# A change to a kernel

A Trainium2 kernel in raw Bass for eight cores. Each change is traced through the code before it is run; then its result is given, and at the end why.

## The inputs

From the reference program:

~~~python
kernel_name = 'mk_decoder_preln_d1_seqx_r8_63e151'
~~~

The reference program's inputs, by name, type and shape, before any split over the cores:

~~~text
x: float32 [4, 256, 256]
itok_BxS_13_99985: int32 [4, 256]
ctx_2048: float32 [4, 256, 256]
L0_attn_Wq: float32 [256, 512]
L0_attn_Wk: float32 [256, 128]
L0_attn_Wv: float32 [256, 128]
L0_attn_Wo: float32 [512, 256]
L0_attn_lambda_q1: float32 [16]
L0_attn_lambda_k1: float32 [16]
L0_attn_lambda_q2: float32 [16]
L0_attn_lambda_k2: float32 [16]
L0_attn_gn_w: float32 [512]
L0_attn_gn_b: float32 [512]
L0_ffn_router_w: float32 [8, 256]
L0_ffn_gate_w: float32 [8, 256, 176]
L0_ffn_up_w: float32 [8, 256, 176]
L0_ffn_down_w: float32 [8, 176, 256]
L0_ffn_s_gate_w: float32 [256, 352]
L0_ffn_s_gate_b: float32 [352]
L0_ffn_s_up_w: float32 [256, 352]
L0_ffn_s_up_b: float32 [352]
L0_ffn_s_down_w: float32 [352, 256]
L0_ffn_s_down_b: float32 [256]
~~~

## The kernel

This version passes the check below. Parts that the changes do not touch are left out, as marked.

~~~python
from contextlib import ExitStack
import numpy as np
import concourse.bass as bass
from concourse import mybir
F32 = mybir.dt.float32
F32R = mybir.dt.float32r
BF16 = mybir.dt.bfloat16
I32 = mybir.dt.int32
U32 = mybir.dt.uint32
ALU = mybir.AluOpType
ACT = mybir.ActivationFunctionType
AX_X = mybir.AxisListType.X
NCORES = 8
P = 128
NB, T, D = 4, 256, 256
NT, ND = T // P, D // P
H, KV, DH = 16, 4, 16
REP = H // KV
VW = 2 * DH
QC, KC = H * VW, KV * VW
NG = KV
NU = 2 * NG
LAMBDA_INIT = 0.2
EPS = 1e-5
E1, VOCAB = 4, 12500
E2, INNER = 8, 176
SI = 2 * INNER
HID = E2 * INNER + SI
NCH = (HID + P - 1) // P
LAST = HID - (NCH - 1) * P
MASKED = -1.0e30
C_ID, C_BLK, C_MASK = 0, P, 2 * P
C_COS, C_SIN = 3 * P, 3 * P + NT * DH
C_IOTA = C_SIN + NT * DH
C_OWN0, C_OWN1 = C_IOTA + E2, C_IOTA + E2 + 1
C_EPS, C_HALF, C_PLUS_HALF = C_OWN1 + 1, C_OWN1 + 2, C_OWN1 + 3
C_SIGN = C_PLUS_HALF + 1
NCONST = C_SIGN + 2
S_GNW, S_GNB, S_LAM, NSMALL = 0, NG, 2 * NG, 2 * NG + 4 * DH
QA = REP * VW
QB = QC - QA
HGROUPS = [(11, 3), (0, 4), (4, 4), (8, 3)]
NSPLIT = len(HGROUPS) - 1
def build(nc, a, out):
    ctx = ExitStack()
    with ctx:
        def sb(name, shape, dt=F32):
            return ctx.enter_context(nc.sbuf_tensor(name, shape, dt))
        def sem(name):
            return ctx.enter_context(nc.semaphore(name))
        wo = sb("wo", [P, NG, D + 1])
        ct = sb("ct", [P, ND, E1, D + 1])
        row_sum = sb("row_sum", [P, 1 + NG + ND * E1])
        sgu = sb("sgu", [P, ND, SI + E2 + SI])
        gu = sb("gu", [P, E2, ND, 2 * INNER])
        dn = sb("dn", [P, NCH, D])
        bias_in, bias = sb("bias_in", [3, 2, 2 * SI]), sb("bias", [1, D])
        const = sb("const", [P, NCONST])
        small = sb("small", [P, NSMALL])
        ident = const[:, C_ID:C_ID + P]
        ident_r = sb("ident_r", [P, P], F32R)
        ident_b = sb("ident_b", [P, P], BF16)
# ... lines 63 to 70 left out
        nmax = sb("nmax", [P, 2, NT, REP])
        sums, inv = sb("sums", [P, 2, NT, 2, REP]), sb("inv", [P, 2, NT, 2, REP])
        ratio = sb("ratio", [P, 2, NT, REP])
        ao = sb("ao", [P, NG, T])
        own_part = sb("own_part", [P, NG, NT, P])
        own = sb("own", [P, NG, P])
        y = sb("y", [P, NG, P])
        gstat, gmv = sb("gstat", [P, NG, 6]), sb("gmv", [P, NG, 2])
        gtmp = sb("gtmp", [P, 4, NG])
        x_own = sb("x_own", [P, D + 1])
        tok = sb("tok", [P, P], I32)
        reached, routed, half_routed = sb("reached", [P, E1 - 1, P]), sb("routed", [P, E1, P]), sb("half_routed", [P, E1, P])
        xb = sb("xb", [P, 2, D + 1])
        stat_b, mv_b, rstd_b = sb("stat_b", [P, 2, 6]), sb("mv_b", [P, 2, 2]), sb("rstd_b", [P, 2])
        half_b, half_sq = sb("half_b", [P, 2]), sb("half_sq", [P, 2])
        xc = sb("xc", [P, 2, D])
        xnt = sb("xnt", [P, 2, ND, P], F32R)
        std, std_parts, std_rows = sb("std", [P, 1]), sb("std_parts", [P, 3], F32R), sb("std_rows", [3, P], F32R)
        bias_rows = sb("bias_rows", [3, 2 * SI], F32R)
        rt = sb("rt", [P, 8, 8])
        top_i = sb("top_i", [P, 8], U32)
        comb = sb("comb", [P, E2])
        result = sb("result", [P, D])
        passed = sb("passed", [P, 64])
        with ExitStack() as attention:
            def sb_a(name, shape, dt=F32):
                return attention.enter_context(nc.sbuf_tensor(name, shape, dt))
            qt, kt = sb_a("qt", [P, H, T], F32R), sb_a("kt", [P, 2, KV, T], F32R)
            stack_q = sb_a("stack_q", [P, NT, H, 2, 4, DH], F32R)
            stack_k = sb_a("stack_k", [P, NT, KV, 2, 4, DH], F32R)
            x_in, xt, wqkv = sb_a("x_in", [P, NT, D]), sb_a("xt", [P, ND, T]), sb_a("wqkv", [P, ND, QC + 2 * KC])
            table = sb_a("table", [P, 2, NT, KC])
            rope, qk = sb_a("rope", [P, 2, NT, QC + KC]), sb_a("qk", [P, NT, QC + KC])
            probs = sb_a("probs", [P, 2, 2, REP * (T + P)])
            scale_t, diff_t = sb_a("scale_t", [P, NT, REP, P]), sb_a("diff_t", [P, 3, REP * P])
            v = sb_a("v", [P, NT, KC])
        n_whole = HGROUPS[NSPLIT][1]
        w_shape = ("gu", [P, E2, ND, 2 * INNER]), ("sgu", [P, ND, SI + E2 + SI]), ("dn", [P, NCH - n_whole, D])
        (gu_hi, sgu_hi, dn_hi), (gu_lo, sgu_lo, dn_lo) = (
            [sb(name + k, shape, F32R) for name, shape in w_shape] for k in ("_hi", "_lo"))
        gate_t, gate_a, hid = sb("gate_t", [P, HID]), sb("gate_a", [P, HID]), sb("hid", [P, HID])
        ht, ht_whole = sb("ht", [P, 2, NCH - n_whole, P], F32R), sb("ht_whole", [P, n_whole, P])
        xm = gate_t[:, 0:ND * E1 * P].rearrange("p (c e t) -> p c e t", c=ND, e=E1)
        hm = gate_a[:, 0:ND * E1 * P].rearrange("p (c e t) -> p c e t", c=ND, e=E1)
        z_tanh, z_sq, zh = (hid[:, k * D:(k + 1) * D] for k in range(3))
        bank = ctx.enter_context(nc.psum_tensor("bank", [P, 8, 512], F32))
        s_x, s_const, s_wk, s_wq, s_wv, s_small, s_own, s_tok = (
            sem("s_" + n) for n in ("x", "const", "wk", "wq", "wv", "small", "own", "tok"))
        s_wo, s_ctx, s_sgu, s_gu, s_dn, s_bias, s_out = (
            sem("s_" + n) for n in ("wo", "ctx", "sgu", "gu", "dn", "bias", "out"))
        f_ready, z_ready, c_ready = sem("f_ready"), sem("z_ready"), sem("c_ready")
        lam_sum, lam_exp, gn_ready = sem("lam_sum"), sem("lam_exp"), sem("gn_ready")
        a_aggr, a_var, a_rstd, a_xc, a_xt_mm, a_xt0, a_xt1 = (
            sem("a_" + n) for n in ("aggr", "var", "rstd", "xc", "xt_mm", "xt0", "xt1"))
        a_table, a_proj, a_v_mm, a_v, a_mul, a_rot, a_rot_b, a_hi, a_lo = (
            sem("a_" + n) for n in ("table", "proj", "v_mm", "v", "mul", "rot", "rot_b", "hi", "lo"))
        a_tk, a_kt0, a_kt1, a_tq, a_qt0, a_qt1 = (sem("a_" + n) for n in ("tk", "kt0", "kt1", "tq", "qt0", "qt1"))
        a_s, a_max, a_exp, a_inv, a_ratio, a_diff, a_scale = (
            [sem("a_%s%d" % (n, t)) for t in range(NT)] for n in ("s", "max", "exp", "inv", "ratio", "diff", "scale"))
        a_part, a_last, a_heads, a_tr, a_pv, a_ao = sem("a_part"), sem("a_last"), sem("a_heads"), sem("a_tr"), sem("a_pv"), sem("a_ao")
        a_ev, a_ev_late = [sem("a_ev%d" % k) for k in range(3)], sem("a_ev_late")
        t_reached, t_routed = sem("t_reached"), sem("t_routed")
        (g_part, g_read, g_half, g_own, g_agg, g_off, g_mean, g_dev, g_mm, g_eps, g_var, g_cen, g_y, g_y_last,
         g_wo) = (
            sem("g_" + n) for n in ("part", "read", "half", "own", "agg", "off", "mean", "dev", "mm", "eps", "var", "cen",
                                    "y", "y_last", "wo"))
        b_x, b_aggr, b_var, b_rstd, b_std, b_xc, b_tr, b_xm, b_xt, b_z, b_act, b_h, b_htr, b_hm, b_y = (
            sem("b_" + n) for n in ("x", "aggr", "var", "rstd", "std", "xc", "tr", "xm", "xt", "z", "act", "h", "htr", "hm",
                                    "y"))
        b_str, b_row, b_up, b_neg, b_re, b_tanh, b_hid, b_ctr, b_ct, b_down, b_out = (
            sem("b_" + n) for n in ("str", "row", "up", "neg", "re", "tanh", "hid", "ctr", "ct", "down", "out"))
        w_hi, w_lo_dve, w_lo_pool, b_xl, b_cl, b_route, b_shared, b_bias_hi, b_bias, w_mean = (
            sem(n) for n in ("w_hi", "w_lo_dve", "w_lo_pool", "b_xl", "b_cl", "b_route", "b_shared", "b_bias_hi", "b_bias", "w_mean"))
        dve_done, pool_done = sem("dve_done"), sem("pool_done")
        S_1, S_0 = (0, 2), 4
        T_BANK, LATE_BANK, O_BANK = (5, 6), (0, 2), 7
        XT_BANK, K_BANK, QA_BANK, QB_BANK, V_BANK, KT_BANK = (0, 1), 2, 3, (5, 6), 7, (1, 2)
        DEV_BANK, G_BANK, WO_BANK, WARM_BANK = (4, 6), (1, 3), 0, 2
        XM_BANK, Z_BANK, HM_BANK, Y_BANK, XN_BANK, STD_BANK = 4, (5, 6), (4, 7), 3, 5, 6
        SG_BANK, SU_BANK, EX_BANK, HT_BANK, DN_BANK = 5, 4, (6, 0, 1, 2, 4, 5, 6, 0), (3, 1, 2, 3), 7
        ROUTER, SHARED_UP = slice(0, E2), slice(E2, E2 + SI)
        def query_bank(g, t):
            return ((4, 3), T_BANK, T_BANK, (O_BANK, O_BANK))[g][t]
        def columns(n):
            return slice(E2 * INNER, HID) if n == 0 else slice((n - 1) * INNER, n * INNER)
        def width(t):
            return T if t == 1 else P
        def prob(u, t):
            c = slice(0, REP * T) if t == 1 else slice(REP * T, REP * (T + P))
            return probs[:, (u // 2) % 2, u % 2, c].rearrange("p (h s) -> p h s", h=REP)
        def score(u, t):
            o = bank[:, S_1[u % 2]:S_1[u % 2] + 2, :] if t == 1 else bank[:, S_0:S_0 + 1, :]
            return o.rearrange("p b (h s) -> p (b h) s", s=width(t))
        def parts(j, t):
            if j == 0:
                dst, src, places = stack_k[:, t, :, :, :, :], qk[:, t, QC:], (slice(0, 2), 2)
            else:
                hs, cols = (slice(0, REP), slice(0, QA)) if j == 1 else (slice(REP, H), slice(QA, QC))
                dst, src, places = stack_q[:, t, hs, :, :, :], qk[:, t, cols], (slice(0, 4, 2), 1)
            dst = dst.rearrange("p g l v d -> p (g l) v d")
            return src.rearrange("p (m d) -> p m d", d=DH), dst[:, :, places[0], :], dst[:, :, places[1], :]
        W_SHARED, W_EXPERT, W_DOWN = 0, ND, ND + E2
        def piece(i):
            if i < W_EXPERT:
                return sgu[:, i, :], sgu_hi[:, i, :], sgu_lo[:, i, :]
            if i < W_DOWN:
                e = i - W_EXPERT
                return gu[:, e, :, :], gu_hi[:, e, :, :], gu_lo[:, e, :, :]
            c0, n = HGROUPS[i - W_DOWN]
            o = slice(at(i - W_DOWN), at(i - W_DOWN) + n)
            return dn[:, c0:c0 + n, :], dn_hi[:, o, :], dn_lo[:, o, :]
        def at(j):
            return sum(n for _, n in HGROUPS[:j])
        DVE_PIECES = (2, 3, 8)
        def low_piece(engine, i):
            w, hi, lo = piece(i)
            return engine.tensor_tensor(lo, w, hi.bitcast(F32), ALU.subtract)
        BLOCKS = ((1, 0), (1, 1), (0, 0))
        HALVES = (slice(0, NG - 1), slice(NG - 1, NG))
        ORDER = (2, 0, 1)
        def transposed_bank(g, k):
            c = 3 * g + ORDER.index(k)
            return T_BANK[c % 2] if c < 3 * (NG - 1) else (S_0, *T_BANK)[ORDER.index(k)]
        PAIRS = (slice(0, REP // 2), slice(REP // 2, REP))
        def head_bank(g, k, h):
            if g == NG - 1 and k != ORDER[0] and h >= PAIRS[1].start:
                return LATE_BANK[ORDER.index(k) - 1]
            return transposed_bank(g, k)
        def evacuated(g, k):
            if g == NG - 2 and k == ORDER[1]:
                return a_ev_late, 1
            return a_ev[k], g + 1 - (g == NG - 1 and k == ORDER[1])
        def pair_evacuated(k, j):
            return a_ev[k], evacuated(NG - 1, k)[1] + j
        def pair_columns(j):
            return slice(PAIRS[j].start * P, PAIRS[j].stop * P)
        def pair_transposed(k, j):
            return 3 * (NG - 1) + 1 + 2 * j + ORDER.index(k)
        block = ctx.enter_context(nc.Block())
        @block.sync
        def _(sp):
            sp.dma_start(x_in[:, :, :], a["x"]).then_inc(s_x, 16)
            sp.dma_start(const[:, :], a["consts"]).then_inc(s_const, 16)
            sp.dma_start(wqkv[:, :, QC:QC + KC], a["wqkv"][:, :, QC:QC + KC]).then_inc(s_wk, 16)
            sp.dma_start(wqkv[:, :, 0:QC], a["wqkv"][:, :, 0:QC]).then_inc(s_wq, 16)
# ... lines 216 to 221 left out
            sp.dma_start(bias_in[:, :, :], a["bias_in"]).then_inc(s_bias, 16)
            sp.dma_start(bias[:, :], a["bias"]).then_inc(s_bias, 16)
            sp.dma_start(sgu[:, :, :], a["sgu"]).then_inc(s_sgu, 16)
            for e in range(0, E2, 2):
# ... lines 226 to 233 left out
        def _(pool):
# ... lines 235 to 240 left out
            pool.wait_ge(a_aggr, NT)
            pool.tensor_tensor(var_a[:, :], mv_a[:, :, 1], eps.to_broadcast([P, NT]), ALU.add).then_inc(a_var, 1)
            pool.wait_ge(a_var, 1)
            pool.tensor_tensor(rstd_a[:, :], var_a[:, :], minus_half.to_broadcast([P, NT]), ALU.pow
# ... lines 245 to 256 left out
            pool.tensor_scalar(gn[:, :, :], small[:, 0:2 * NG].rearrange("p (k g) -> p k g", k=2),
                               1.0 - LAMBDA_INIT, None, ALU.mult).then_inc(gn_ready, 1)
            pool.tensor_tensor(centre[:, :], ident, const[:, C_BLK:C_BLK + P], ALU.subtract).then_inc(gn_ready, 1)
            for t in range(NT):
                pool.wait_ge(a_mul, t + 1)
                pool.tensor_tensor(qk[:, t, QA:QC], rope[:, 0, t, QA:QC], rope[:, 1, t, QA:QC], ALU.add
                                   ).then_inc(a_rot_b, 1)
            def scale(g, t):
                pool.wait_ge(a_inv[t], g + 1)
                if g > 0:
                    pool.wait_ge(a_tr, 3 * g if t == 1 else 3 * g - 2)
                whole = slice(0, REP),
                for hs in (slice(h, h + 1) for h in range(REP)) if g == NG - 1 and t == 1 else whole:
                    n = hs.stop - hs.start
                    pool.tensor_tensor(scale_t[:, t, hs, :], ident.unsqueeze(1).to_broadcast([P, n, P]),
                                       inv[:, g % 2, t, 0, hs].unsqueeze(2).to_broadcast([P, n, P]), ALU.mult
                                       ).then_inc(a_scale[t], 1)
            def difference(g):
                first, second = prob(2 * g, 0), prob(2 * g + 1, 0)
                pool.wait_ge(a_ratio[0], g + 1)
                pool.tensor_tensor(second, second, ratio[:, g % 2, 0, :].unsqueeze(2).to_broadcast([P, REP, P]), ALU.mult
                                   ).then_inc(a_part, 1)
                pool.wait_ge(a_part, g + 1)
                pool.tensor_tensor(first, first, second, ALU.add).then_inc(a_diff[0], 1)
            def own_tokens(g):
                pool.wait_ge(a_ao, g + 1)
                for t, col in ((0, C_OWN0), (1, C_OWN1)):
                    pool.tensor_tensor(own_part[:, g, t, :], ao[:, g, t * P:(t + 1) * P],
                                       const[:, col:col + 1].to_broadcast([P, P]), ALU.mult).then_inc(g_part, 1)
                pool.wait_ge(g_part, 2 * g + 2)
                pool.tensor_tensor(own[:, g, :], own_part[:, g, 0, :], own_part[:, g, 1, :], ALU.add).then_inc(g_own, 1)
            scale(0, 0)
            difference(0)
            for g in range(NG):
                scale(g, 1)
                if g > 0:
                    own_tokens(g - 1)
                if g == NG - 2:
                    pool.wait_ge(t_reached, E1 + 1)
                    pool.tensor_tensor(routed[:, 1:E1 - 1, :], reached[:, 0:E1 - 2, :], reached[:, 1:, :], ALU.subtract
                                       ).then_inc(t_routed, 1)
                    pool.wait_ge(t_routed, 1)
                    pool.tensor_tensor(half_routed[:, :, :].rearrange("p e t -> p (e t)"), routed[:, :, :].rearrange("p e t -> p (e t)"),
                                       const[:, C_PLUS_HALF:C_PLUS_HALF + 1].to_broadcast([P, E1 * P]), ALU.mult
                                       ).then_inc(t_routed, 1)
                if g + 1 < NG:
                    scale(g + 1, 0)
                if g + 2 < NG:
                    difference(g + 1)
            def low(i):
                pool.wait_ge(w_hi, i + 1)
                low_piece(pool, i).then_inc(w_lo_pool, 1)
            low(0)
            for k, gs in enumerate(HALVES):
                pool.wait_ge(g_eps, k + 1)
                pool.tensor_tensor(gtmp[:, 3, gs], gtmp[:, 2, gs], minus_half.to_broadcast([P, gs.stop - gs.start]),
                                   ALU.pow).then_inc(g_var, 1)
            low(1)
            for k in range(2):
                pool.wait_ge(b_aggr, k + 1)
                pool.tensor_tensor(var_b[:, k:k + 1], mv_b[:, k, 1:2], eps, ALU.add).then_inc(b_var, 1)
                pool.wait_ge(b_var, k + 1)
                pool.tensor_tensor(rstd_b[:, k:k + 1], var_b[:, k:k + 1], minus_half, ALU.pow).then_inc(b_rstd, 1)
                pool.wait_ge(b_rstd, k + 1)
                if k == 1:
                    pool.tensor_tensor(std[:, :], var_b[:, k:k + 1], rstd_b[:, k:k + 1], ALU.mult).then_inc(b_std, 1)
                    pool.wait_ge(b_std, 1)
                    pool.tensor_tensor(std_parts[:, 0:2], std[:, :].to_broadcast([P, 2]), const[:, C_SIGN:C_SIGN + 2],
                                       ALU.mult).then_inc(b_std, 1)
                    pool.wait_ge(b_std, 2)
                    pool.tensor_tensor(std_parts[:, 2:3], std[:, :], std_parts[:, 0:1].bitcast(F32), ALU.subtract
                                       ).then_inc(b_std, 1)
                pool.tensor_scalar(half_b[:, k:k + 1], rstd_b[:, k:k + 1], 0.5, None, ALU.mult).then_inc(pool_done, 1)
                pool.wait_ge(pool_done, 2 * k + 1)
                pool.tensor_tensor(half_sq[:, k:k + 1], half_b[:, k:k + 1], rstd_b[:, k:k + 1], ALU.mult
                                   ).then_inc(pool_done, 1)
                if k == 0:
                    pool.wait_ge(b_bias_hi, 1)
                    pool.tensor_tensor(bias_rows[:, :], bias_rows[:, :].bitcast(F32), bias_in[:, 1, :], ALU.subtract
                                       ).then_inc(b_bias, 1)
                for i in ((4, 5, 6), (7, 9, *range(W_DOWN, W_DOWN + NSPLIT)))[k]:
                    low(i)
        @block.scalar
        def _(act):
            act.preload_act_table(ACT.Exp)
            act.wait_ge(a_xt_mm, 1)
            act.activation(xt[:, :, 0:P], bank[:, XT_BANK[0], 0:D].rearrange("p (c t) -> p c t", c=ND), ACT.Copy
                           ).then_inc(a_xt0, 1)
            act.wait_ge(lam_sum, 1)
            act.activation(lam[:, 2:4], lam[:, 0:2], ACT.Exp).then_inc(lam_exp, 1)
            def high(j):
                act.wait_ge(a_rot if j < 2 else a_rot_b, j % 2 + 1)
                for t in range(NT) if j < 2 else (j - 2,):
                    src, hi, lo = parts(min(j, 2), t)
                    n = src.shape[1]
                    ins = act.activation(hi, src.unsqueeze(2).to_broadcast([P, n, 2, DH]), ACT.Copy)
                ins.then_inc(a_hi, 1)
            def keys(t):
                act.wait_ge(a_tk, t + 1)
                act.wait_ge(z_ready, 3)
                for l in range(t, 2):
                    r = slice(64 * l, 64 * l + 64)
                    ins = act.activation(kt[r, l, :, t * P:(t + 1) * P],
                                         bank[r, KT_BANK[t], :].rearrange("p (g s) -> p g s", g=KV), ACT.Copy)
                ins.then_inc(a_kt0, 1)
            def queries(g):
                act.wait_ge(a_tq, NT * g + 1)
                act.activation(qt[:, REP * g:REP * (g + 1), 0:P],
                               bank[:, query_bank(g, 0), :].rearrange("p (h s) -> p h s", h=REP), ACT.Copy,
                               scale=DH ** -0.5).then_inc(a_qt0, 1)
            def values():
                act.wait_ge(a_v_mm, 1)
                act.wait_ge(a_rstd, 1)
                for t in range(NT):
                    ins = act.activation(v[:, t, :], bank[:, V_BANK, t * KC:(t + 1) * KC], ACT.Copy,
                                         scale=rstd_a[:, t:t + 1])
                ins.then_inc(a_v, 1)
            def exps(u, t):
                g, l = u // 2, u % 2
                act.wait_ge(a_max[t], u + 1)
                if g >= 2:
                    act.wait_ge(a_tr, 3 * (g - 2) + 3)
                for h in range(REP):
                    ins = act.activation(prob(u, t)[:, h, :], score(u, t)[:, h, :], ACT.Exp,
                                         bias=nmax[:, u % 2, t, h:h + 1], accum_out=sums[:, g % 2, t, l, h:h + 1])
                ins.then_inc(a_exp[t], 1)
            def evacuate(g, k):
                act.wait_ge(a_tr, 3 * g + ORDER.index(k) + 1)
                act.activation(diff_t[:, k, :], bank[:, transposed_bank(g, k), :], ACT.Copy).then_inc(a_ev[k], 1)
            def take_pair(j):
                cols = pair_columns(j)
                act.wait_ge(a_tr, pair_transposed(ORDER[1], j))
                act.activation(diff_t[:, ORDER[1], cols], bank[:, head_bank(NG - 1, ORDER[1], PAIRS[j].start), cols],
                               ACT.Copy).then_inc(a_ev[ORDER[1]], 1)
            def outputs(g):
                act.wait_ge(a_pv, g + 1)
                act.activation(ao[:, g, :], bank[:, O_BANK, 0:T], ACT.Copy).then_inc(a_ao, 1)
            def high_piece(i):
                w, hi, _ = piece(i)
                act.activation(hi, w, ACT.Copy).then_inc(w_hi, 1)
# ... lines 397 to 421 left out
            act.wait_ge(s_sgu, 16)
            act.wait_ge(s_gu, 16 * (E2 // 2))
            act.wait_ge(s_dn, 32)
            evacuate(NG - 1, 2)
# ... lines 426 to 429 left out
            act.wait_ge(g_read, 1)
            act.activation(own_part[:, NG - 1, 0, :], bank[:, O_BANK, 0:P], ACT.Copy, scale=const[:, C_OWN0:C_OWN0 + 1]
                           ).then_inc(g_half, 1)
            for g in range(NG - 1):
                act.wait_ge(g_var, 1)
                act.wait_ge(g_cen, g + 1)
                act.activation(y[:, g, :], own[:, g, :], ACT.Identity, scale=gtmp[:, 3, g:g + 1],
                               bias=gn[:, 1, g:g + 1]).then_inc(g_y, 1)
            def residual(k, b):
                act.wait_ge(b_xc, k + 1)
                act.activation(xb[:, k, :], bank[:, b, 0:D + 1], ACT.Copy).then_inc(b_x, 1)
            high_piece(2)
            act.wait_ge(s_bias, 32)
            act.activation(bias_rows[:, :], bias_in[:, 0, :], ACT.Copy).then_inc(b_bias_hi, 1)
            residual(0, WO_BANK)
            for i in range(3, 7):
                high_piece(i)
            act.wait_ge(pool_done, 2)
            for h in range(ND):
                act.wait_ge(b_z, h + 1)
                cols = slice(h * P, (h + 1) * P)
                act.activation(z_tanh[:, cols], bank[:, Z_BANK[h], 0:P], ACT.Tanh, scale=half_b[:, 0:1])
                act.activation(z_sq[:, cols], bank[:, Z_BANK[h], 0:P], ACT.Square, scale=rstd_b[:, 0:1]
                               ).then_inc(b_act, 1)
                for i in ((7,), range(8, W_DOWN + NSPLIT))[h]:
                    high_piece(i)
            act.wait_ge(b_tr, 2)
            act.activation(xnt[:, 0, :, :], bank[:, XN_BANK, 0:D].rearrange("p (c t) -> p c t", c=ND), ACT.Copy
                           ).then_inc(b_xt, 1)
            residual(1, Y_BANK)
            act.wait_ge(b_str, 1)
            act.activation(std_rows[:, :], bank[0:3, STD_BANK, 0:P], ACT.Copy).then_inc(b_row, 1)
            act.wait_ge(b_neg, 1)
            act.activation(rt[:, 1, :], bank[:, SU_BANK, ROUTER], ACT.Exp, bias=rt[:, 0, 5:6],
                           scale=rstd_b[:, 1:2], accum_out=rt[:, 0, 1:2]).then_inc(b_re, 1)
            def gate(n):
                src = bank[:, SG_BANK, 0:SI] if n == 0 else bank[:, EX_BANK[n - 1], 0:INNER]
                act.wait_ge(b_up, n + 1)
                act.activation(gate_t[:, columns(n)], src, ACT.Tanh, scale=half_b[:, 1:2]).then_inc(b_tanh, 1)
            def hidden_t(j):
                c0, n = HGROUPS[j]
                act.wait_ge(b_ctr, j + 1)
                src = bank[:, HT_BANK[j], 0:n * P].rearrange("p (c t) -> p c t", c=n)
                if j == NSPLIT:
                    act.activation(ht_whole[:, :, :], src, ACT.Copy).then_inc(b_ct, 1)
                    return
                o = ht[:, 0, at(j):at(j) + n, :]
                if c0 + n == NCH:
                    act.activation(o[:, 0:n - 1, :], src[:, 0:n - 1, :], ACT.Copy)
                    act.activation(o[0:LAST, n - 1, :], src[0:LAST, n - 1, :], ACT.Copy).then_inc(b_ct, 1)
                else:
                    act.activation(o, src, ACT.Copy).then_inc(b_ct, 1)
            act.wait_ge(pool_done, 4)
            for n in range(5):
                gate(n)
# ... lines 485 to 493 left out
        def _(dve):
            steps, turn = [0], [0]
            def mark(ins):
                ins.then_inc(dve_done, 1)
                steps[0] += 1
            def settle():
                dve.wait_ge(dve_done, steps[0])
            def apart():
                k = turn[0] = (turn[0] + 1) % 64
                dve.tensor_copy(passed[:, k:k + 1], one_col)
# ... lines 504 to 514 left out
            for t in range(NT):
                dve.wait_ge(a_aggr, t + 1)
                dve.tensor_scalar(x_in[:, t, :], x_in[:, t, :], mv_a[:, t, 0:1], None, ALU.subtract).then_inc(a_xc, 1)
            dve.wait_ge(s_const, 16)
            dve.tensor_copy(ident_r[:, :], ident)
# ... lines 520 to 529 left out
            settle()
            dve.tensor_reduce(lam[:, 0:2], lams[:, 0:4:2, :], AX_X, ALU.add).then_inc(lam_sum, 1)
            def rotate(j, which=range(2)):
                dve.wait_ge(a_proj, j + 1)
# ... lines 534 to 557 left out
            def low(j):
                dve.wait_ge(a_hi, j + 1)
                for t in range(NT) if j < 2 else (j - 2,):
                    src, hi, lo = parts(min(j, 2), t)
                    ins = dve.tensor_tensor(lo, src, hi[:, :, 0, :].bitcast(F32), ALU.subtract)
                ins.then_inc(a_lo, 1)
            def keys():
                dve.wait_ge(a_tk, 2)
                dve.wait_ge(z_ready, 3)
                dve.tensor_copy(kt[0:64, 0, :, P:], bank[0:64, KT_BANK[1], :].rearrange("p (g s) -> p g s", g=KV)
                                ).then_inc(a_kt1, 1)
            def queries(g):
                dve.wait_ge(a_tq, NT * g + 2)
                dve.tensor_scalar(qt[:, REP * g:REP * (g + 1), P:],
                                  bank[:, query_bank(g, 1), :].rearrange("p (h s) -> p h s", h=REP), DH ** -0.5, None,
                                  ALU.mult).then_inc(a_qt1, 1)
            def maxima(u, t):
                dve.wait_ge(a_s[t], u + 1)
                dve.tensor_reduce(nmax[:, u % 2, t, :], score(u, t), AX_X, ALU.max, negate=True).then_inc(a_max[t], 1)
            def ratios(g, t):
                gb = g % 2
                dve.wait_ge(a_exp[t], 2 * g + 2)
                dve.reciprocal(inv[:, gb, t, :, :], sums[:, gb, t, :, :]).then_inc(a_inv[t], 1)
                dve.wait_ge(a_inv[t], g + 1)
                dve.scalar_tensor_tensor(ratio[:, gb, t, :], inv[:, gb, t, 1, :], lam[:, 5:6], sums[:, gb, t, 0, :],
                                         ALU.mult, ALU.mult).then_inc(a_ratio[t], 1)
            def difference(g, t):
                dve.wait_ge(a_ratio[t], g + 1)
                apart()
                for h in range(REP):
                    p = prob(2 * g, t)[:, h, :]
                    ins = dve.scalar_tensor_tensor(p, prob(2 * g + 1, t)[:, h, :], ratio[:, g % 2, t, h:h + 1], p,
                                                   ALU.mult, ALU.add)
                    if g == NG - 1 and t == 1:
                        ins.then_inc(a_heads, 1)
                if g < NG - 1 or t == 0:
                    ins.then_inc(a_diff[1] if t == 1 else a_last, 1)
            def evacuate(g, k):
                dve.wait_ge(a_tr, 3 * g + ORDER.index(k) + 1)
                dve.tensor_copy(diff_t[:, k, :], bank[:, transposed_bank(g, k), :]).then_inc(evacuated(g, k)[0], 1)
            def take_pair(j):
                cols = pair_columns(j)
                dve.wait_ge(a_tr, pair_transposed(ORDER[2], j))
                dve.tensor_copy(diff_t[:, ORDER[2], cols], bank[:, head_bank(NG - 1, ORDER[2], PAIRS[j].start), cols]
                                ).then_inc(a_ev[ORDER[2]], 1)
            def group_stats(g):
                if g < NG - 1:
                    dve.wait_ge(a_ao, g + 1)
                    mark(dve.bn_stats(gstat[:, g, :], ao[:, g, :]))
                else:
                    dve.wait_ge(a_pv, NG)
                    dve.bn_stats(gstat[:, g, :], bank[:, O_BANK, 0:T]).then_inc(g_read, 1)
            def group_aggr(g):
                if g < NG - 1:
                    settle()
                else:
                    dve.wait_ge(g_read, 1)
                dve.bn_aggr(gmv[:, g, :], gstat[:, g, :]).then_inc(g_agg, 1)
            def group_means(k, gs):
                dve.wait_ge(g_off, k + 1)
                mark(dve.tensor_copy(gtmp[:, 1, gs], bank[:, DEV_BANK[k], gs]))
                copied = steps[0]
                dve.wait_ge(g_mean, k + 1)
                mark(dve.tensor_copy(gtmp[:, 0, gs], bank[:, G_BANK[k], 0:2 * NG].rearrange("p (g s) -> p g s", s=2)[:, gs, 0]))
                dve.wait_ge(dve_done, copied)
                dve.tensor_tensor(gtmp[:, 1, gs], gtmp[:, 1, gs], gtmp[:, 1, gs], ALU.mult).then_inc(g_dev, 1)
            def group_vars(k, gs):
                dve.wait_ge(g_mm, k + 1)
                dve.tensor_scalar(gtmp[:, 2, gs], bank[:, G_BANK[k], 0:2 * NG].rearrange("p (g s) -> p g s", s=2)[:, gs, 1],
                                  EPS, None, ALU.add).then_inc(g_eps, 1)
            def centred(g):
                dve.tensor_scalar(own[:, g, :], own[:, g, :], gtmp[:, 0, g:g + 1], gn[:, 0, g:g + 1], ALU.subtract,
                                  ALU.mult).then_inc(g_cen, 1)
            row_mats = x_own[:, :].unsqueeze(1), wo, ct[:, :, :, :].rearrange("p c e d -> p (c e) d")
            row_at = 0, 1, 1 + NG
            def reach(e, o):
                dve.wait_ge(s_tok, 16)
                dve.tensor_scalar(o, tok[:, :], float(e * (VOCAB // E1)), None, ALU.is_ge).then_inc(t_reached, 1)
            def row_sums(m, loaded, first, n):
                dve.wait_ge(loaded, 16)
                c = row_at[m] + first
                mark(dve.tensor_reduce(row_sum[:, c:c + n], row_mats[m][:, first:first + n, 0:D], AX_X, ALU.add))
            def row_means(m, first, n):
                settle()
                c = row_at[m] + first
                dve.tensor_scalar(row_mats[m][:, first:first + n, D], row_sum[:, c:c + n], 1.0 / D, None, ALU.mult
                                  ).then_inc(w_mean, 1)
# ... lines 645 to 671 left out
            for g in range(NG):
# ... lines 673 to 685 left out
                if g == 1:
                    reach(E1 - 1, routed[:, E1 - 1, :])
                    dve.tensor_scalar(routed[:, 0, :], tok[:, :], float(VOCAB // E1), None, ALU.is_lt).then_inc(t_reached, 1)
                if g == NG - 1:
                    group_stats(g - 2)
# ... lines 691 to 722 left out
            group_vars(1, HALVES[1])
            settle()
            centred(NG - 1)
            row_sums(2, s_ctx, 2, 2)
            dve.wait_ge(g_cen, NG)
            dve.wait_ge(g_var, 2)
            dve.tensor_scalar(y[:, NG - 1, :], own[:, NG - 1, :], gtmp[:, 3, NG - 1:], gn[:, 1, NG - 1:], ALU.mult, ALU.add
                              ).then_inc(g_y_last, 1)
            row_sums(2, s_ctx, E1, 2)
            def norm(k):
                src = bank[:, (WO_BANK, Y_BANK)[k], :]
                dve.tensor_scalar(xc[:, k, :], src[:, 0:D], src[:, D:D + 1], None, ALU.subtract).then_inc(b_xc, 1)
                dve.wait_ge(b_xc, k + 1)
                mark(dve.bn_stats(stat_b[:, k, :], xc[:, k, :]))
            def variance(k):
                dve.bn_aggr(mv_b[:, k, :], stat_b[:, k, :]).then_inc(b_aggr, 1)
            def masked(dst, src, mask, done):
                for es in (slice(0, E1 // 2), slice(E1 // 2, E1)):
                    dve.tensor_tensor(dst[:, es, :], src.unsqueeze(1).to_broadcast([P, E1 // 2, P]), mask[:, es, :],
                                      ALU.mult).then_inc(done, 1)
            dve.wait_ge(g_wo, 1)
            norm(0)
            dve.wait_ge(b_tr, 1)
            dve.wait_ge(t_routed, 1)
            settle()
            for c in range(ND):
                masked(xm[:, c, :, :], bank[:, XM_BANK, c * P:(c + 1) * P], routed, b_xm)
                if c == 0:
                    variance(0)
            def low_weights(i):
                dve.wait_ge(w_hi, i + 1)
                low_piece(dve, i).then_inc(w_lo_dve, 1)
            low_weights(2)
            row_means(2, 0, E1)
            row_sums(2, s_ctx, 6, 1)
            for h in range(ND):
                cols = slice(h * P, (h + 1) * P)
                dve.wait_ge(b_act, h + 1)
                dve.scalar_tensor_tensor(zh[:, cols], z_tanh[:, cols], 1.0, z_sq[:, cols], ALU.add, ALU.mult
                                         ).then_inc(b_h, 1)
                if h == 0:
                    row_sums(2, s_ctx, 7, 1)
                dve.wait_ge(b_htr, h + 1)
                dve.wait_ge(t_routed, 2)
                masked(hm[:, h, :, :], bank[:, HM_BANK[h], 0:P], half_routed, b_hm)
                if h == 0:
                    row_means(2, E1, E1)
            low_weights(3)
            low_weights(8)
            dve.wait_ge(b_y, 1)
            norm(1)
            settle()
            apart()
            variance(1)
            dve.wait_ge(b_xt, 1)
            dve.tensor_tensor(xnt[:, 1, :, :], bank[:, XN_BANK, 0:D].rearrange("p (c t) -> p c t", c=ND),
                              xnt[:, 0, :, :].bitcast(F32), ALU.subtract).then_inc(b_xl, 1)
            done = []
            def gated(n):
                src = bank[:, SG_BANK, 0:SI] if n == 0 else bank[:, EX_BANK[n - 1], 0:INNER]
                dve.wait_ge(b_tanh, n + 1)
                mark(dve.scalar_tensor_tensor(gate_a[:, columns(n)], gate_t[:, columns(n)], 1.0, src, ALU.add, ALU.mult))
                done.append(steps[0])
            def hidden(n):
                up = bank[:, SU_BANK, SHARED_UP] if n == 0 else bank[:, EX_BANK[n - 1], INNER:2 * INNER]
                dve.wait_ge(dve_done, done[n])
                if n == 0:
                    dve.wait_ge(b_shared, 1)
                dve.scalar_tensor_tensor(hid[:, columns(n)], gate_a[:, columns(n)],
                                         half_sq[:, 1:2] if n == 0 else comb[:, n - 1:n], up, ALU.mult, ALU.mult
                                         ).then_inc(b_hid, 1)
            def low_hidden(j):
                c0, n = HGROUPS[j]
                dve.wait_ge(b_ct, j + 1)
                whole = n - (c0 + n == NCH)
                src = bank[:, HT_BANK[j], 0:n * P].rearrange("p (c t) -> p c t", c=n)
                hi, lo = (ht[:, k, at(j):at(j) + n, :] for k in range(2))
                ins = dve.tensor_tensor(lo[:, 0:whole, :], src[:, 0:whole, :], hi[:, 0:whole, :].bitcast(F32),
                                        ALU.subtract)
                if whole < n:
                    ins = dve.tensor_tensor(lo[0:LAST, whole, :], src[0:LAST, whole, :],
                                            hi[0:LAST, whole, :].bitcast(F32), ALU.subtract)
                ins.then_inc(b_cl, 1)
            dve.wait_ge(b_route, 1)
            dve.wait_ge(b_rstd, 2)
            mark(dve.tensor_reduce(rt[:, 0, 0:1], bank[:, SU_BANK, ROUTER], AX_X, ALU.max, negate=True))
            settle()
            dve.tensor_tensor(rt[:, 0, 5:6], rt[:, 0, 0:1], rstd_b[:, 1:2], ALU.mult).then_inc(b_neg, 1)
            dve.wait_ge(b_re, 1)
            mark(dve.reciprocal(rt[:, 0, 2:3], rt[:, 0, 1:2]))
            settle()
            apart()
            mark(dve.tensor_scalar(rt[:, 2, :], rt[:, 1, :], rt[:, 0, 2:3], None, ALU.mult))
            settle()
            apart()
            mark(dve.max(rt[:, 3, :], rt[:, 2, :]))
            settle()
            apart()
            mark(dve.max_index(top_i[:, :], rt[:, 3, :], rt[:, 2, :]))
            mark(dve.tensor_tensor(rt[:, 0, 3:4], rt[:, 3, 0:1], rt[:, 3, 1:2], ALU.add))
            settle()
            mark(dve.reciprocal(rt[:, 0, 4:5], rt[:, 0, 3:4]))
            mark(dve.tensor_copy(rt[:, 4, :], top_i[:, :]))
            gated(0)
            settle()
            dve.wait_ge(pool_done, 4)
            mark(dve.tensor_scalar(rt[:, 5, 0:2], rt[:, 3, 0:2], rt[:, 0, 4:5], half_sq[:, 1:2], ALU.mult, ALU.mult))
            hidden(0)
            settle()
            iota = const[:, C_IOTA:C_IOTA + E2]
            mark(dve.tensor_scalar(rt[:, 6, :], iota, rt[:, 4, 0:1], rt[:, 5, 0:1], ALU.is_equal, ALU.mult))
            mark(dve.tensor_scalar(rt[:, 7, :], iota, rt[:, 4, 1:2], rt[:, 5, 1:2], ALU.is_equal, ALU.mult))
            settle()
            mark(dve.tensor_tensor(comb[:, :], rt[:, 6, :], rt[:, 7, :], ALU.add))
            gated(1)
            for n in range(1, E2 + 1):
                if n < E2:
                    gated(n + 1)
                hidden(n)
                if n in (3, 6, 8):
                    low_hidden((3, 6, 8).index(n))
            dve.wait_ge(b_x, 2)
            dve.wait_ge(b_down, 1)
            dve.tensor_tensor(result[:, :], bank[:, DN_BANK, 0:D], xb[:, 1, 0:D], ALU.add).then_inc(b_out, 1)
        @block.tensor
        def _(pe):
            def warm(b, n):
                for _ in range(n):
                    pe.matmul(bank[:, b, :], filler[:, 0:P], filler[:, :], start=True, stop=True)
            def transposed(o, src, n):
                for c in range(n):
                    last = pe.transpose(o[:, c * P:(c + 1) * P], src[:, c * P:(c + 1) * P], ident)
                return last
# ... lines 856 to 858 left out
            for t in range(NT):
                pe.wait_ge(a_xc, t + 1)
                transposed(bank[:, XT_BANK[t], :], x_in[:, t, :], ND).then_inc(a_xt_mm, 1)
            def projection(t, o, cols, cs=range(ND)):
                pe.wait_ge((a_xt0, a_xt1)[t], 1)
                for c in cs:
                    last = pe.matmul(o, xt[:, c, t * P:(t + 1) * P], wqkv[:, c, cols], start=c == 0, stop=c == ND - 1)
                return last
            def keys(t):
                pe.wait_ge(z_ready, 3)
                pe.wait_ge(a_lo, 1)
                for g in range(KV):
                    last = pe.matmul(bank[:, KT_BANK[t], g * P:(g + 1) * P],
                                     stack_k[:, t, g, :, :, :].rearrange("p l v d -> p (l v d)"), ident_r[:, :],
                                     start=True, stop=True)
                last.then_inc(a_tk, 1)
            def queries(g, t):
# ... lines 876 to 938 left out
            def group_mean(k, gs):
                pe.wait_ge(g_agg, gs.stop)
                n = slice(2 * gs.start, 2 * gs.stop)
                pe.matmul(bank[:, DEV_BANK[k], gs], centre[:, :], gmv[:, gs, 0], start=True, stop=True,
                          skip_group_check=True).then_inc(g_off, 1)
                pe.matmul(bank[:, G_BANK[k], n], blk, gmv[:, gs, :].rearrange("p g s -> p (g s)"), start=True,
                          stop=False, skip_group_check=True).then_inc(g_mean, 1)
            def group_var(k, gs):
                pe.wait_ge(g_dev, k + 1)
                pe.matmul(bank[:, G_BANK[k], 2 * gs.start + 1:2 * gs.stop:2], blk, gtmp[:, 1, gs], start=False, stop=True,
                          skip_group_check=True).then_inc(g_mm, 1)
            pe.wait_ge(s_wk, 16)
            for t in range(NT):
# ... lines 952 to 1028 left out
            for g in range(NG):
                pe.wait_ge(*(g_y, g + 1) if g < NG - 1 else (g_y_last, 1))
                last = pe.matmul(bank[:, WO_BANK, 0:D + 1], y[:, g, :], wo[:, g, :], start=False, stop=g == NG - 1,
                                 skip_group_check=True)
            last.then_inc(g_wo, 1)
            def gates(h, cs, es=range(E1)):
                cols = slice(h * P, (h + 1) * P)
                for c in cs:
                    for e in es:
                        pe.wait_ge(b_xm, 2 * c + 1 + e // (E1 // 2))
                        last = pe.matmul(bank[:, Z_BANK[h], 0:P], xm[:, c, e, :], ct[:, c, e, cols],
                                         start=c == 0 and e == 0, stop=c == ND - 1 and e == E1 - 1)
                if c == ND - 1 and e == E1 - 1:
                    last.then_inc(b_z, 1)
            def downs(c, es):
                pe.wait_ge(w_mean, 3 + c)
                for e in es:
                    pe.wait_ge(b_hm, 2 * c + 1 + e // (E1 // 2))
                    last = pe.matmul(bank[:, Y_BANK, 0:D + 1], hm[:, c, e, :], ct[:, c, e, :], start=False,
                                     stop=c == ND - 1 and e == E1 - 1, skip_group_check=True)
                return last
            def gated_t(h):
                pe.wait_ge(b_h, h + 1)
                pe.transpose(bank[:, HM_BANK[h], 0:P], zh[:, h * P:(h + 1) * P], ident).then_inc(b_htr, 1)
            warm(WARM_BANK, 3)
            pe.wait_ge(b_xc, 1)
# ... lines 1055 to 1061 left out
            gates(1, (ND - 1,), range(E1 // 2, E1))
            pe.wait_ge(b_x, 1)
            pe.matmul(bank[:, Y_BANK, 0:D + 1], ident, xb[:, 0, :], start=True, stop=False, skip_group_check=True)
            downs(0, range(0, 2))
# ... lines 1066 to 1074 left out
            def low_part(i):
                if i in DVE_PIECES:
                    pe.wait_ge(w_lo_dve, DVE_PIECES.index(i) + 1)
                else:
                    pe.wait_ge(w_lo_pool, i + 1 - sum(k < i for k in DVE_PIECES))
            def high_rows(o, lhs, rhs, start):
                pe.matmul(o, lhs, rhs[0], start=start, stop=False, skip_group_check=True)
                pe.matmul(o, lhs, rhs[1], start=False, stop=False, skip_group_check=True)
            def split(o, lhs, rhs, start, stop):
                high_rows(o, lhs[0], rhs, start)
                return pe.matmul(o, lhs[1], rhs[0], start=False, stop=stop, skip_group_check=True)
            def deviations():
                pe.wait_ge(b_std, 3)
                pe.transpose(bank[0:3, STD_BANK, 0:P], std_parts[:, :].bitcast(F32), ident).then_inc(b_str, 1)
            def shared_bias(o, k):
                return pe.matmul(o, std_rows[:, :], bias_rows[:, k * SI:(k + 1) * SI], start=False,
                                 stop=True, skip_group_check=True)
            def shared_product(o, cols):
                for c in range(ND):
                    low_part(W_SHARED + c)
# ... lines 1095 to 1102 left out
            pe.wait_ge(b_xt, 1)
            shared_product(bank[:, SU_BANK, 0:E2 + SI], slice(SI, SI + E2 + SI)).then_inc(b_route, 1)
            shared_product(bank[:, SG_BANK, 0:SI], slice(0, SI))
            pe.wait_ge(b_bias, 1)
            pe.wait_ge(b_row, 1)
            shared_bias(bank[:, SG_BANK, 0:SI], 0).then_inc(b_up, 1)
            def expert(n):
                low_part(W_EXPERT + n - 1)
                if n > 4:
                    pe.wait_ge(b_hid, 1 if n < 7 else n - 5)
                for c in range(ND):
                    last = split(bank[:, EX_BANK[n - 1], 0:2 * INNER], [xnt[:, k, c, :] for k in range(2)],
                                 (gu_hi[:, n - 1, c, :], gu_lo[:, n - 1, c, :]), c == 0, c == ND - 1)
                last.then_inc(b_up, 1)
            def hidden_t(j, ready):
                c0, n = HGROUPS[j]
                pe.wait_ge(b_hid, ready)
                if j == NSPLIT:
                    pe.wait_ge(b_cl, 1)
                for c in range(c0, c0 + n):
                    r = P if c < NCH - 1 else LAST
                    last = pe.transpose(bank[0:r, HT_BANK[j], (c - c0) * P:(c - c0 + 1) * P], hid[:, c * P:c * P + r],
                                        ident)
                last.then_inc(b_ctr, 1)
# ... lines 1127 to 1143 left out
            expert(1)
            pe.wait_ge(b_re, 1)
            shared_bias(bank[:, SU_BANK, SHARED_UP], 1).then_inc(b_shared, 1)
            expert(2)
            expert(3)
# ... lines 1149 to 1179 left out
def by_partition(w):
    return np.ascontiguousarray(w.reshape(w.shape[0] // P, P, w.shape[1]).transpose(1, 0, 2))
def kernel(**inputs):
# ... lines 1183 to 1188 left out
    bias, none = np.concatenate([i["s_gate_b"], i["s_up_b"]]), np.zeros(2 * SI, np.float32)
# ... lines 1190 to 1202 left out
    for core in range(NCORES):
# ... lines 1204 to 1208 left out
    aps = {name: nc.dram_tensor("dram_" + name, arr.shape, mybir.dt.from_np(arr.dtype), kind="ExternalInput").ap()
           for name, arr in in_maps[0].items()}
    out = nc.dram_tensor("out", (P, D), F32, kind="ExternalOutput").ap()
# ... lines 1212 to 1216 left out
~~~

## The check

Each version is built for the chip and then run in the instruction-level simulator with its race detector on. The run must end, and the outputs must be finite and agree with the reference within bounds. A version can fail by a data race, a semaphore race, a deadlock, NaN or inf, wrong values, a read of memory that it has not written, or a refusal by the build. The simulator fills memory that was never written with NaN and refuses most reads of bytes that still belong to an earlier tile.

## Change 1, to the kernel above

~~~diff
--- before.py
+++ after.py
@@ -83,11 +83,12 @@
         xb = sb("xb", [P, 2, D + 1])
         stat_b, mv_b, rstd_b = sb("stat_b", [P, 2, 6]), sb("mv_b", [P, 2, 2]), sb("rstd_b", [P, 2])
         half_b, half_sq = sb("half_b", [P, 2]), sb("half_sq", [P, 2])
+        quarter_sq = sb("quarter_sq", [P, 1])
         xc = sb("xc", [P, 2, D])
         xnt = sb("xnt", [P, 2, ND, P], F32R)
         std, std_parts, std_rows = sb("std", [P, 1]), sb("std_parts", [P, 3], F32R), sb("std_rows", [3, P], F32R)
         bias_rows = sb("bias_rows", [3, 2 * SI], F32R)
-        rt = sb("rt", [P, 8, 8])
+        top, second = sb("top", [P, E2]), sb("second", [P, E2])
         top_i = sb("top_i", [P, 8], U32)
         comb = sb("comb", [P, E2])
         result = sb("result", [P, D])
@@ -112,7 +113,7 @@
         ht, ht_whole = sb("ht", [P, 2, NCH - n_whole, P], F32R), sb("ht_whole", [P, n_whole, P])
         xm = gate_t[:, 0:ND * E1 * P].rearrange("p (c e t) -> p c e t", c=ND, e=E1)
         hm = gate_a[:, 0:ND * E1 * P].rearrange("p (c e t) -> p c e t", c=ND, e=E1)
-        z_tanh, z_sq, zh = (hid[:, k * D:(k + 1) * D] for k in range(3))
+        z_tanh, zh = (hid[:, k * D:(k + 1) * D] for k in range(2))
         bank = ctx.enter_context(nc.psum_tensor("bank", [P, 8, 512], F32))
         s_x, s_const, s_wk, s_wq, s_wv, s_small, s_own, s_tok = (
             sem("s_" + n) for n in ("x", "const", "wk", "wq", "wv", "small", "own", "tok"))
@@ -148,6 +149,8 @@
         DEV_BANK, G_BANK, WO_BANK, WARM_BANK = (4, 6), (1, 3), 0, 2
         XM_BANK, Z_BANK, HM_BANK, Y_BANK, XN_BANK, STD_BANK = 4, (5, 6), (4, 7), 3, 5, 6
         SG_BANK, SU_BANK, EX_BANK, HT_BANK, DN_BANK = 5, 4, (6, 0, 1, 2, 4, 5, 6, 0), (3, 1, 2, 3), 7
+        RT_BANK = 3
+        top_e, gap, share, weight, first = (bank[:, RT_BANK, 384 + 8 * k:384 + 8 * (k + 1)] for k in range(5))
         ROUTER, SHARED_UP = slice(0, E2), slice(E2, E2 + SI)
         def query_bank(g, t):
             return ((4, 3), T_BANK, T_BANK, (O_BANK, O_BANK))[g][t]
@@ -311,6 +314,7 @@
                 pool.wait_ge(g_eps, k + 1)
                 pool.tensor_tensor(gtmp[:, 3, gs], gtmp[:, 2, gs], minus_half.to_broadcast([P, gs.stop - gs.start]),
                                    ALU.pow).then_inc(g_var, 1)
+            pool.wait_ge(g_y_last, 1)
             low(1)
             for k in range(2):
                 pool.wait_ge(b_aggr, k + 1)
@@ -330,6 +334,9 @@
                 pool.wait_ge(pool_done, 2 * k + 1)
                 pool.tensor_tensor(half_sq[:, k:k + 1], half_b[:, k:k + 1], rstd_b[:, k:k + 1], ALU.mult
                                    ).then_inc(pool_done, 1)
+                if k == 1:
+                    pool.wait_ge(pool_done, 2 * k + 2)
+                    pool.tensor_scalar(quarter_sq[:, :], half_sq[:, 1:2], 0.5, None, ALU.mult).then_inc(pool_done, 1)
                 if k == 0:
                     pool.wait_ge(b_bias_hi, 1)
                     pool.tensor_tensor(bias_rows[:, :], bias_rows[:, :].bitcast(F32), bias_in[:, 1, :], ALU.subtract
@@ -449,7 +456,7 @@
                 act.wait_ge(b_z, h + 1)
                 cols = slice(h * P, (h + 1) * P)
                 act.activation(z_tanh[:, cols], bank[:, Z_BANK[h], 0:P], ACT.Tanh, scale=half_b[:, 0:1])
-                act.activation(z_sq[:, cols], bank[:, Z_BANK[h], 0:P], ACT.Square, scale=rstd_b[:, 0:1]
+                act.activation(bank[:, Z_BANK[h], 0:P], bank[:, Z_BANK[h], 0:P], ACT.Square, scale=rstd_b[:, 0:1]
                                ).then_inc(b_act, 1)
                 for i in ((7,), range(8, W_DOWN + NSPLIT))[h]:
                     high_piece(i)
@@ -460,8 +467,8 @@
             act.wait_ge(b_str, 1)
             act.activation(std_rows[:, :], bank[0:3, STD_BANK, 0:P], ACT.Copy).then_inc(b_row, 1)
             act.wait_ge(b_neg, 1)
-            act.activation(rt[:, 1, :], bank[:, SU_BANK, ROUTER], ACT.Exp, bias=rt[:, 0, 5:6],
-                           scale=rstd_b[:, 1:2], accum_out=rt[:, 0, 1:2]).then_inc(b_re, 1)
+            act.wait_ge(pool_done, 3)
+            act.activation(share[:, 0:2], gap[:, 0:2], ACT.Tanh, scale=half_b[:, 1:2]).then_inc(b_re, 1)
             def gate(n):
                 src = bank[:, SG_BANK, 0:SI] if n == 0 else bank[:, EX_BANK[n - 1], 0:INNER]
                 act.wait_ge(b_up, n + 1)
@@ -758,7 +765,7 @@
             for h in range(ND):
                 cols = slice(h * P, (h + 1) * P)
                 dve.wait_ge(b_act, h + 1)
-                dve.scalar_tensor_tensor(zh[:, cols], z_tanh[:, cols], 1.0, z_sq[:, cols], ALU.add, ALU.mult
+                dve.scalar_tensor_tensor(zh[:, cols], z_tanh[:, cols], 1.0, bank[:, Z_BANK[h], 0:P], ALU.add, ALU.mult
                                          ).then_inc(b_h, 1)
                 if h == 0:
                     row_sums(2, s_ctx, 7, 1)
@@ -804,36 +811,28 @@
                                             hi[0:LAST, whole, :].bitcast(F32), ALU.subtract)
                 ins.then_inc(b_cl, 1)
             dve.wait_ge(b_route, 1)
-            dve.wait_ge(b_rstd, 2)
-            mark(dve.tensor_reduce(rt[:, 0, 0:1], bank[:, SU_BANK, ROUTER], AX_X, ALU.max, negate=True))
-            settle()
-            dve.tensor_tensor(rt[:, 0, 5:6], rt[:, 0, 0:1], rstd_b[:, 1:2], ALU.mult).then_inc(b_neg, 1)
-            dve.wait_ge(b_re, 1)
-            mark(dve.reciprocal(rt[:, 0, 2:3], rt[:, 0, 1:2]))
+            dve.wait_ge(b_x, 2)
+            mark(dve.max(top[:, :], bank[:, SU_BANK, ROUTER]))
             settle()
             apart()
-            mark(dve.tensor_scalar(rt[:, 2, :], rt[:, 1, :], rt[:, 0, 2:3], None, ALU.mult))
+            mark(dve.max_index(top_i[:, :], top[:, :], bank[:, SU_BANK, ROUTER]))
+            mark(dve.tensor_scalar(gap[:, 0:1], top[:, 0:1], top[:, 1:2], None, ALU.subtract))
+            dve.tensor_scalar(gap[:, 1:2], top[:, 1:2], top[:, 0:1], None, ALU.subtract).then_inc(b_neg, 1)
+            settle()
+            mark(dve.tensor_copy(top_e, top_i[:, :]))
+            dve.wait_ge(b_re, 1)
+            dve.wait_ge(pool_done, 5)
+            mark(dve.tensor_scalar(weight[:, 0:2], share[:, 0:2], 1.0, quarter_sq[:, :], ALU.add, ALU.mult))
             settle()
             apart()
-            mark(dve.max(rt[:, 3, :], rt[:, 2, :]))
+            iota = const[:, C_IOTA:C_IOTA + E2]
+            mark(dve.tensor_scalar(first, iota, top_e[:, 0:1], weight[:, 0:1], ALU.is_equal, ALU.mult))
+            mark(dve.tensor_scalar(second[:, :], iota, top_e[:, 1:2], weight[:, 1:2], ALU.is_equal, ALU.mult))
             settle()
-            apart()
-            mark(dve.max_index(top_i[:, :], rt[:, 3, :], rt[:, 2, :]))
-            mark(dve.tensor_tensor(rt[:, 0, 3:4], rt[:, 3, 0:1], rt[:, 3, 1:2], ALU.add))
-            settle()
-            mark(dve.reciprocal(rt[:, 0, 4:5], rt[:, 0, 3:4]))
-            mark(dve.tensor_copy(rt[:, 4, :], top_i[:, :]))
+            mark(dve.tensor_tensor(comb[:, :], first, second[:, :], ALU.add))
             gated(0)
-            settle()
             dve.wait_ge(pool_done, 4)
-            mark(dve.tensor_scalar(rt[:, 5, 0:2], rt[:, 3, 0:2], rt[:, 0, 4:5], half_sq[:, 1:2], ALU.mult, ALU.mult))
             hidden(0)
-            settle()
-            iota = const[:, C_IOTA:C_IOTA + E2]
-            mark(dve.tensor_scalar(rt[:, 6, :], iota, rt[:, 4, 0:1], rt[:, 5, 0:1], ALU.is_equal, ALU.mult))
-            mark(dve.tensor_scalar(rt[:, 7, :], iota, rt[:, 4, 1:2], rt[:, 5, 1:2], ALU.is_equal, ALU.mult))
-            settle()
-            mark(dve.tensor_tensor(comb[:, :], rt[:, 6, :], rt[:, 7, :], ALU.add))
             gated(1)
             for n in range(1, E2 + 1):
                 if n < E2:
~~~

### Trace

1. Hunks in order.
 - Buffers: adds `quarter_sq` [P,1]; replaces `rt` with `top` and `second` [P,8].
 - `z_sq` goes, and `zh` moves to `hid[:, D:2D]`.
 - `RT_BANK = 3`: `top_e`, `gap`, `share`, `weight`, `first` are PSUM columns 384..423 of bank 3.
 - Pool: waits `g_y_last` before `low(1)`.
 - Pool, k=1: writes `quarter_sq`, a fifth `pool_done`.
 - ACT: Square is written in place in `Z_BANK[h]`.
 - ACT: the router Exp becomes a Tanh from `gap` to `share`, after `b_neg` and `pool_done` 3.
 - DVE: `zh` reads the square from PSUM.
 - DVE: the routing block is rewritten, and the `b_rstd` wait gives way to `b_x` 2.

2. Pool wait. `g_y_last` comes from DVE after `dve.wait_ge(g_var, 2)`. Both `g_var` increments are in the Pool loop directly before the new wait, and `g_cen` needs nothing from `low(1)`. `low(0)` is issued earlier still. No cycle arises among the printed lines.

3. `pool_done` counts. At k=0 the increments give 1 and 2; at k=1 they give 3 (`half_b`), 4 (`half_sq`), 5 (`quarter_sq`). `pool.wait_ge(pool_done, 2 * k + 2)` is 4, so `half_sq[:, 1:2]` is complete before it is halved. ACT's wait for 3 covers `half_b[:, 1:2]`; DVE's wait for 5 covers `quarter_sq`. All increments come from Pool, each gated on the last within k. The waits still mean what they say.

4. Square in place. For h=0, ACT reads bank 5 into `z_tanh`, then squares bank 5 onto itself, and increments `b_act`. DVE reads bank 5 after `dve.wait_ge(b_act, h + 1)`. For h=1 the bank is 6. Can a later writer of bank 5 or 6 come too soon? `XN_BANK` 5 is filled from the second normalised row, which DVE produces in `norm(1)`, after both `zh` operations in its queue; `deviations()` writes bank 6 after `b_std` 3, behind `variance(1)`. The exact waits for the XN transposes are in a left-out part. The operand rules hold: fp32 PSUM write by ACT, and one PSUM tensor input with `z_tanh` in SBUF on DVE. `zh` at `hid[:, D:2D]` no longer meets any live `z_sq`.

5. Arithmetic. With logits l1 ≥ l2 before scaling by rstd, `gap` holds l1−l2 and l2−l1. Tanh with scale rstd/2 gives `share`, and (1+share)·0.5·`half_sq` is the normalised two-way softmax weight times `half_sq`. This equals the old `rt[:, 5]` in exact arithmetic. The positive rstd leaves the ranking unchanged. The new values match.

6. Operand legality in the DVE block. `dve.max` reads eight logits from PSUM bank 4 into SBUF `top`; `max_index` has `top` in SBUF and logits in PSUM. `first` reads `iota` from SBUF with two PSUM pointer scalars, and the Trainium skill's PSUM page says pointer scalars do not count against the one PSUM tensor input. `comb` has `first` in PSUM and `second` in SBUF. All writes into PSUM are fp32, including the converting copy to `top_e`. No refusal is visible.

7. Column overlap in bank 3. `HT_BANK[0]` and `HT_BANK[3]` are 3, and both groups have n=3, giving columns 0..383. `Y_BANK` 3 uses 0..256. The new columns 384..423 touch none of these bytes, so against these users only bank sharing remains to be checked.

8. Bank 3 against PE and the residual. Down products finish before `norm(1)`, via `b_y`. ACT's `residual(1, Y_BANK)` read ends at `b_x` 2, and DVE waits `dve.wait_ge(b_x, 2)` before its first bank-3 write. The shared hidden transposes use chunks 11..13, which need `hid` from `hidden(0)`. DVE issues `comb`, then `gated(0)`, then `hidden(0)` after `dve.wait_ge(dve_done, done[n])`; that count includes every earlier marked operation, so the last read of `first` is finished before `b_hid` reaches 1. The call with its `ready` value is left out, but the data need implies at least 1. PE is kept out of the bank meanwhile.

9. Bank 3 between DVE and ACT. Does anything order every DVE access against the Tanh? DVE issues:
 - `max`, marked, settled;
 - `max_index` and `gap[:, 0:1]`, both marked;
 - `gap[:, 1:2]` with `.then_inc(b_neg, 1)`;
 - `settle()`;
 - `mark(dve.tensor_copy(top_e, top_i[:, :]))`;
 - `dve.wait_ge(b_re, 1)`.
 
 ACT waits `b_neg` 1 and `pool_done` 3, then reads `gap[:, 0:2]` and writes `share[:, 0:2]`, and increments `b_re`. The two `gap` writes precede the Tanh: DVE is a strict FIFO and the second carries `b_neg`. The `weight` operation follows `b_re`.

10. The copy to `top_e` stands between them. Its `settle()` waits only for `dve_done`, which covers `max`, `max_index` and the first `gap`; it does not wait for ACT. `b_re` is waited on only after the copy. In the other direction, ACT waits for `b_neg`, incremented by the instruction before the copy, so nothing makes ACT wait for the copy. Thus once `b_neg` is 1, the DVE write of columns 384..391 and the ACT read of 392..393 and write of 400..401 are mutually unordered.

11. Are disjoint columns enough? The skill's PSUM page says no: two different engines on one bank and 32-partition quadrant collide even at disjoint columns, for ACT and DVE, reads and writes alike. Both accesses cover all 128 partitions of bank 3. The passing kernel respects this: in `keys(1)` ACT takes partitions 64..127 while DVE takes 0..63 of the same bank, and ACT's scaled read of `O_BANK` waits for `g_read` although DVE only reads there. The copy has no such guard.

12. Could another wait close it by chance? `pool_done` 3 comes from Pool after `b_rstd` 2, which depends on `variance(1)`, earlier on DVE. ACT's preceding `b_row` wait is likewise upstream. None of them follows the copy. The pair stays open.

13. Remaining places. `shared_bias` into bank 4 waits `b_re`, and `max_index` read bank 4 before `b_neg`, so that bank is safe. `second` and `comb` follow `settle()`, and `apart()` stands before the pointer-scalar use of `weight`. Every new name has a writer before its first read among the printed lines.

14. Weighing: values, counts and space of the columns hold. The fault expected first is the unordered `tensor_copy(top_e, ...)` on DVE against the Tanh on ACT in PSUM bank 3, a bank conflict that the race detector should report. The remaining doubt is whether the checker counts two non-TensorE engines at disjoint columns.

Verdict before the run: it fails with a data race (chance of passing: 10 in 100).

### Result

The version failed with a data race.

~~~text
PsumBankConflict: PSUM bank conflict (core 0): Activation READ(bank) and the earlier DVE WRITE(bank) both use PSUM bank 3, partitions 0-31, and nothing orders them: the earlier instruction is DVE instruction #168 and engine Activation is only synchronized with DVE instructions through #167.
Prior Instruction I-730 : DVE TensorCopy wait:S[dve_done]>=31 out=[dt.float32@bank_set+1920:[[4096, 128], [1, 8]]] in=[dt.uint32@top_i_set:[[8, 128], [1, 8]]]  update:S[dve_done]++1
Current Instruction I-395 : ACT Activation wait:S[pool_done]>=3 out=[dt.float32@bank_set+1936:[[4096, 128], [1, 2]]] in=[dt.float32@bank_set+1928:[[4096, 128], [1, 2]], 0, dt.float32@half_b_set+1:[[2, 128], [1, 1]], 0] func=ActivationFunctionType.Tanh  update:S[b_re]++1
~~~

## Trying a fix

Step 10 found it. DVE #168, the copy waiting for `dve_done` 31, writes 1920 = 3·512 + 384, `top_e`. ACT's Tanh reads 1928, `gap`, and writes 1936, `share`, synchronized only through #167, the `b_neg` increment. The copy has to follow `b_re`.

~~~diff
--- before.py
+++ after.py
@@ -820,6 +820,6 @@
             dve.tensor_scalar(gap[:, 1:2], top[:, 1:2], top[:, 0:1], None, ALU.subtract).then_inc(b_neg, 1)
             settle()
+            dve.wait_ge(b_re, 1)
             mark(dve.tensor_copy(top_e, top_i[:, :]))
-            dve.wait_ge(b_re, 1)
             dve.wait_ge(pool_done, 5)
             mark(dve.tensor_scalar(weight[:, 0:2], share[:, 0:2], 1.0, quarter_sq[:, :], ALU.add, ALU.mult))
~~~

The Tanh increments `b_re` on completion, so every later DVE access to bank 3 is ordered after it. The Tanh does not need the copy, so no cycle arises, and `settle()` before `first` still covers the copy through an unchanged count. The remaining risk is a hidden second fault: left-out waits around banks 3, 5 and 6, or a value outside the bounds. The printed waits make both unlikely. Chance of passing: 86 in 100.

The patched version passed the check.

The run confirms that the copy placed behind `dve.wait_ge(b_re, 1)` removes the reported conflict and that nothing it hid fails the check; the patched version was not run on a chip. The patch cures the fault: the Tanh now lies between the `b_neg` and `b_re` signals with no DVE access to bank 3 beside it. It gives up the copy's overlap with the Tanh and keeps the whole change. The copy did not strictly have to follow `b_re`, as the try says: placed ahead of the `b_neg` increment, with `max_index` settled before it, it would be ordered against the Tanh as well.

## Why change 1 failed

The rule that decides the case is in the Trainium skill's page on PSUM: two engines are kept apart by bank and 32-partition quadrant, not by address. Before the change the index copy went to `rt[:, 4, :]` in SBUF, so it needed no order against ACT's PSUM accesses.

A chip would be exposed too: the skill states that colliding ScalarE and VectorE accesses raise `PSUM_COLLISION`, mostly with wrong reads, and with writes mostly dropped unless they meet only a read. Whether these two short instructions overlap in time was not tested.

The trace in hindsight. The forecast was right. Steps 10 and 11 decided it, and both hold. One detail of step 12 is false: in the printed code ACT does not wait for `b_row`, it increments it; the wait in question is `act.wait_ge(b_str, 1)`, for PE's transpose of `std_parts`, which does not carry the copy either, and the message confirms that ACT is synchronized with DVE only through #167, so the conclusion stands. Steps 4 and 8 rested in part on left-out waits for the XN transposes and on the left-out `ready` value; the patched version's pass shows no conflict there. The failing run settles step 14's doubt: the checker does count ACT against DVE at disjoint columns.

To carry over. When small scratch values of two engines move from SBUF into one PSUM bank, list every access to that bank in the same 32-partition quadrants between the signal and the answering wait. Each must be finished before the signal, stand behind the answering wait, or be ordered against the other engine's accesses by a further wait, whatever the columns; accesses in different quadrants of the bank need no such order.
